# A change to a kernel

A Trainium2 kernel in raw Bass. Each change is traced through the code before it is run; then its result is given, and at the end why.

## The inputs

From the reference program:

~~~python
kernel_name = 'mk_early_fusion_d1_tok_img1024_r4_3e199c'
~~~

The reference program's inputs, by name, type and shape:

~~~text
x: float32 [32, 3, 96, 96]
txt: float32 [32, 128, 256]
L0_tok_W_lin: float32 [256, 768]
L0_tok_b_lin: float32 [256]
L0_tok_class_token: float32 [1, 1, 256]
L0_tok_position_embeddings: float32 [1, 37, 256]
L0_attn_Wq: float32 [256, 256]
L0_attn_bq: float32 [256]
L0_attn_Wk: float32 [256, 256]
L0_attn_bk: float32 [256]
L0_attn_Wv: float32 [256, 256]
L0_attn_bv: float32 [256]
L0_attn_Wp: float32 [256, 256]
L0_attn_bp: float32 [256]
L0_ffn_norm_weight: float32 [256]
L0_ffn_router_w: float32 [8, 256]
L0_ffn_router_b: float32 [8]
L0_ffn_fc1_w: float32 [8, 1024, 256]
L0_ffn_fc1_b: float32 [8, 1024]
L0_ffn_fc2_w: float32 [8, 256, 1024]
L0_ffn_fc2_b: float32 [8, 256]
~~~

## The kernel

This version passes the check below. Parts that the changes do not touch are left out, as marked.

~~~python
from contextlib import ExitStack
import numpy as np
import concourse.bass as bass
from concourse import mybir
F32 = mybir.dt.float32
F32R = mybir.dt.float32r
BF16 = mybir.dt.bfloat16
U32 = mybir.dt.uint32
I32 = mybir.dt.int32
ALU = mybir.AluOpType
ACT = mybir.ActivationFunctionType
AX = mybir.AxisListType
B, CH, IMG, PATCH = 32, 3, 96, 16
NP = (IMG // PATCH) ** 2
F = CH * PATCH * PATCH
D = 256
NTXT = 128
T = 1 + NP + NTXT
NH, HD = 16, 16
HC = 128 // HD
STEP = 4
TPAD = 168
S = TPAD // STEP * (STEP - 1)
TE = T + 1
NE, FF = 8, 1024
NTOK = B * T
CAP = NTOK // NE
# ... lines 28 to 31 left out
KD = D // 128
KFF = FF // 128
GB = 3
NG = -(-B // GB)
SEG = 128 // NE
SEGT = NTOK // SEG
A = 110
NA = CAP // A
NK = SEGT // A
NCOL = NK * NE * SEG
TPE = NK * SEG
NV = 5
HALF = CAP // 2
# ... lines 45 to 51 stand in the diff
HROWS = 112
PAIR = 2 * T
PADC = PAIR + 4
BIG0 = T - 128
SMALL = 65
SK = 28
XP = ((0, 1), (1, 4), (4, NG))
HP = ((0, 1), (1, 3), (3, 6), (6, NPAIR))
CF = {}
CB = {}
def _columns():
    f32, bf = {}, {}
    f32["ident"] = np.eye(128)
# ... lines 65 to 69 left out
    f32["same_expert"] = (p[:, None] // SEG == p[None, :] // SEG) * 1.0
    f32["earlier_seg"] = ((p[:, None] // SEG == p[None, :] // SEG) & (p[:, None] < p[None, :])) * 1.0
# ... lines 72 to 76 left out
    on_act = (i > NCAND - ONACT) * 0.5
    digits = [float(DIGIT ** (HALF_STEPS - 1 - t)) * -i + on_act for t in range(HALF_STEPS)]
    f32["cand_steps"] = np.broadcast_to(np.concatenate([d * TOP for d in digits] + digits), (128, STEPS * (NCAND + 1)))
    f32["cand_least"] = np.broadcast_to(np.where(i[1:] > NCAND - ONACT, 2.0 * CAP - NTOK, CAP), (128, NCAND))
    keys = np.array([s // (STEP - 1) * STEP + s % (STEP - 1) for s in range(S)])
    t = np.arange(T)
    m = np.where(keys[None, :] > t[:, None], NEG, 0.0)
    bf["ident_b"] = np.eye(128)
    bf["mask_big"] = np.tile(m[BIG0:, SK:], (1, 4))
    ms = np.zeros((128, NH * SK))
    ms[:BIG0] = np.tile(m[:BIG0, :SK], (1, NH))
    bf["mask_small"] = ms
    bf["iota"] = np.broadcast_to(np.arange(A), (128, A))
# ... lines 90 to 95 stand in the diff
        at = 0
        for name, a in cols.items():
            table[name] = (at, at + a.shape[1])
            at += a.shape[1]
        out.append(np.concatenate([np.asarray(a, np.float32) for a in cols.values()], axis=1).astype(dt))
    return out
def build(nc, xT, wl, h0, addrows, clsrows, minus, watt, vecs, rowv, w1, w2, const_f, const_b, out):
    ctx = ExitStack()
    with ctx:
        def sb(name, shape, dt=F32):
            return ctx.enter_context(nc.sbuf_tensor(name, shape, dt))
        def sem(name):
            return ctx.enter_context(nc.semaphore(name))
        xn_rows = nc.dram_tensor("xn_rows", (NTOK, D), F32, kind="Internal").ap()
# ... lines 110 to 117 left out
        vec_s = sb("vec_s", [128, 3 * KD + NE * KFF + KD * NE + NE * KD])
        bq_s, bk_s, bvT = [vec_s[:, i * KD:(i + 1) * KD] for i in range(3)]
        b1_s = vec_s[:, 3 * KD:3 * KD + NE * KFF].rearrange("p (e f) -> p e f", e=NE)
        rw_s = vec_s[:, 3 * KD + NE * KFF:3 * KD + NE * KFF + KD * NE].rearrange("p (k n) -> p k n", k=KD)
        b2_s = vec_s[:, 3 * KD + NE * KFF + KD * NE:].rearrange("p (e k) -> p e k", e=NE)
# ... lines 123 to 131 left out
        cnt, met = sb("cnt", [128, NCAND]), sb("met", [128, NCAND])
        digit, thr_s = sb("digit", [128, 1]), sb("thr_s", [128, 2])
        H = sb("H", [128, NT * D])
# ... lines 135 to 149 left out
        W1 = cut(H, 2, KD, FF)
        W2 = cut(H, 2, KFF, D)
        R_ARENA = sb("r_arena", [128, 8520])
        at[0] = 0
        xT_s = cut(R_ARENA, KF, B * NP)
# ... lines 155 to 164 left out
        h_raw = cut(R_ARENA, 4, HALF)
# ... lines 166 to 171 left out
        at[0] = NA * D + 4 * HALF
# ... lines 173 to 181 left out
        VAL = cut(R_ARENA, NCOL, NV + 1, dt=BF16)
# ... lines 183 to 210 left out
        xeT_hi, xeT_lo = sb("xeT_hi", [128, KD, CAP], F32R), sb("xeT_lo", [128, KD, CAP], F32R)
        W1_hi, W1_lo = sb("W1_hi", [128, KD, FF], F32R), sb("W1_lo", [128, KD, FF], F32R)
        W2_hi, W2_lo = sb("W2_hi", [128, KFF, D], F32R), sb("W2_lo", [128, KFF, D], F32R)
        hT_hi, hT_lo = sb("hT_hi", [128, KFF, CAP], F32R), sb("hT_lo", [128, KFF, CAP], F32R)
        ps_all = ctx.enter_context(nc.psum_tensor("ps_all", [128, 8, 512], F32))
        def bank(i):
            return ps_all[:, i, :]
        def v_rows(i, w, j):
            return V[:, i].rearrange("p w x -> p (w x)")[:, w * 272 - 16 * w + j * 32:w * 272 - 16 * w + j * 32 + 32]
        x_in = [sem(f"x_in{i}") for i in range(3)]
        h_in = [sem(f"h_in{i}") for i in range(4)]
        wl_in, add_in, cf_in, cb_in, w_in, vec_in, row_in = [sem(n) for n in (
            "wl_in", "add_in", "cf_in", "cb_in", "w_in", "vec_in", "row_in")]
        addend_ready = sem("addend_ready")
        cls_moved = [sem(f"cls_moved{i}") for i in range(3)]
        moved = [sem(f"moved{i}") for i in range(NPAIR)]
        emb_mm, emb_ready = sem("emb_mm"), sem("emb_ready")
        bvB_ready, bpe_done, bpe_ready = sem("bvB_ready"), sem("bpe_done"), sem("bpe_ready")
        pinit_done, minus_in, minus_set = sem("pinit_done"), sem("minus_in"), sem("minus_set")
        ln1_chain, ln1_stats, rs1_chain, rs1_ready, xn1_ready = [sem(n) for n in (
            "ln1_chain", "ln1_stats", "rs1_chain", "rs1_ready", "xn1_ready")]
        ln2_chain, ln2_stats, rs2_chain, rs2_ready, xc_ready, xn2_ready = [sem(n) for n in (
            "ln2_chain", "ln2_stats", "rs2_chain", "rs2_ready", "xc_ready", "xn2_ready")]
        bp_added, t1_done, xnT_ready, q_done, q_ready, k_done, k_ready, v_done, v_ready = [sem(n) for n in (
            "bp_added", "t1_done", "xnT_ready", "q_done", "q_ready", "k_done", "k_ready", "v_done", "v_ready")]
        q_hi_ready, k_hi_ready, rows_done, max_ready, mt_done, mT_ready = [sem(n) for n in (
            "q_hi_ready", "k_hi_ready", "rows_done", "max_ready", "mt_done", "mT_ready")]
        st_done, exp_done, causal_done, pv_done, rs_sum, yT_ready, proj_done, resid_ready = [sem(n) for n in (
            "st_done", "exp_done", "causal_done", "pv_done", "rs_sum", "yT_ready", "proj_done", "resid_ready")]
        t2_done, xn2T_ready, logit_done, logit_ready = [sem(n) for n in (
            "t2_done", "xn2T_ready", "logit_done", "logit_ready")]
        h_stored = sem("h_stored")
        qk_packed = [sem(f"qk_packed{i}") for i in range(3)]
        m_packed = [sem(f"m_packed{i}") for i in range(3)]
        passed = {eng: sem(f"passed_{n}") for n, eng in (("pool", nc.gpsimd), ("act", nc.scalar), ("dve", nc.vector),
                                                       ("pe", nc.tensor), ("sp", nc.sync))}
        xnK_ready = sem("xnK_ready")
        xn_stored = [sem("xn_stored0"), sem("xn_stored1")]
        sm_chain, sm_shift, sm_exp, probs_ready, pt_done, R_ready = [sem(n) for n in (
            "sm_chain", "sm_shift", "sm_exp", "probs_ready", "pt_done", "R_ready")]
        bits_split, cand_ready, cand_chain, digit_ready = [sem(n) for n in (
            "bits_split", "cand_ready", "cand_chain", "digit_ready")]
        cnt_ready, cnt_act, tot_done, thr_ready = [sem(n) for n in ("cnt_ready", "cnt_act", "tot_done", "thr_ready")]
        sl_chain, cnt2_ready, off_done, slots_ready, st_t_done = [sem(n) for n in (
            "sl_chain", "cnt2_ready", "off_done", "slots_ready", "st_t_done")]
        oh_ready, idx_done, tok_chain, tok_ready = [sem(n) for n in ("oh_ready", "idx_done", "tok_chain", "tok_ready")]
        gathered = sem("gathered")
        xet_done, xeT_ready, fc1_done, h_ready, fc2_done, y_ready = [sem(n) for n in (
            "xet_done", "xeT_ready", "fc1_done", "h_ready", "fc2_done", "y_ready")]
        scattered = sem("scattered")
        vals_ready, warm_set, warm_in, slot_chain, ohw_ready, idxw_done, wslot0_ready = [sem(n) for n in (
            "vals_ready", "warm_set", "warm_in", "slot_chain", "ohw_ready", "idxw_done", "wslot0_ready")]
        w1_in, w2_in = [sem("w1_in0"), sem("w1_in1")], [sem("w2_in0"), sem("w2_in1")]
        y_evac, yt_done = sem("y_evac"), sem("yt_done")
        w1_hi_ready, w1_split, w2_hi_ready, w2_split = [sem(n) for n in (
            "w1_hi_ready", "w1_split", "w2_hi_ready", "w2_split")]
        xe_hi_ready, gelu_done = sem("xe_hi_ready"), sem("gelu_done")
        def apart(eng):
            eng.sem_inc(passed[eng], 1)
        block = ctx.enter_context(nc.Block())
        ROUNDS = range(-4, B + 2)
        @block.sync
        def _(sp):
            cols = [slice(a * GB * NP, min(B, z * GB) * NP) for a, z in XP]
            def load_x(i):
                sp.dma_start(xT_s[:, :, cols[i]], xT[:, :, cols[i]]).then_inc(x_in[i], 16)
# ... lines 277 to 289 left out
            def pack(n):
# ... lines 291 to 296 left out
                for row, src in enumerate((q_hi, q_hi, q_lo)):
                    sp.dma_start(Qp[32 * row:32 * row + 32, i, :, :].bitcast(F32), src[:, h, :, :].bitcast(F32)).then_inc(qk_packed[i], 16)
                sp.wait_ge(k_ready, n + 1)
                for row, src in enumerate((k_hi, k_lo, k_hi)):
# ... lines 301 to 303 left out
            def pack_max(n):
                sp.wait_ge(mT_ready, n + 1)
                sp.dma_start(Qp[MROW:MROW + 2, n % 3, :, :].bitcast(F32), mT[0:NH, n % 2, :].bitcast(F32))\
                  .then_inc(m_packed[n % 3], 16)
# ... lines 308 to 329 left out
            move_embedded(3)
            load_h(3)
            for b in ROUNDS:
                n, u = divmod(b, 2)
                if 0 <= b + 2 < B:
                    pack(b + 2)
                if b == -1:
                    move_embedded(4)
                    move_embedded(5)
                    sp.wait_ge(h_in[2], 16)
                    sp.wait_ge(h_in[3], 16)
                    place_cls(3, NPAIR, 2)
                    move_embedded(6)
# ... lines 343 to 352 stand in the diff
            for e in range(2):
                sp.dma_start(W1[:, e, :, :], w1[e].rearrange("(k p) f -> p k f", p=128)).then_inc(w1_in[e], 16)
                sp.dma_start(W2[:, e, :, :], w2[e].rearrange("(k p) d -> p k d", p=128)).then_inc(w2_in[e], 16)
            def weights(e, u):
                sp.wait_ge(w1_split, KD * e - KD)
                apart(sp)
                sp.dma_start(W1[:, u, :, :], w1[e].rearrange("(k p) f -> p k f", p=128)).then_inc(w1_in[u], 16)
                sp.wait_ge(w2_split, KFF * e - KFF)
                apart(sp)
                sp.dma_start(W2[:, u, :, :], w2[e].rearrange("(k p) d -> p k d", p=128)).then_inc(w2_in[u], 16)
            with sp.Fori(1, NE // 2) as it:
                for u in range(2):
                    weights(2 * it + u, u)
            sp.wait_ge(scattered, 16 * NA * NE)
        @block.gpsimd
        def _(pool):
# ... lines 369 to 376 left out
            def rstd1(n):
                pool.wait_ge(ln1_stats, RT * n + RT)
                apart(pool)
                pool.tensor_scalar(vv[0:A, :], mv[0:A, :, 1], EPS, 1.0, ALU.add, ALU.mult).then_inc(rs1_chain, 1)
                pool.wait_ge(rs1_chain, n + 1)
                apart(pool)
                pool.tensor_tensor(rs[0:A, :], vv[0:A, :], kf("minus_half")[0:A], ALU.pow).then_inc(rs1_ready, 1)
            def add_bp(n):
                pool.wait_ge(xn1_ready, RT * n + RT)
                apart(pool)
                if n == 0:
                    pool.wait_ge(bpe_ready, 1)
                    apart(pool)
                for r in range(RT):
                    pool.tensor_tensor(H4[0:A, n, r, :], H4[0:A, n, r, :], bpe[0:A, :], ALU.add).then_inc(bp_added, 1)
            def scale2(p):
                pool.wait_ge(ln2_stats, RT * p + RT)
                apart(pool)
# ... lines 395 to 397 left out
                apart(pool)
                pool.tensor_tensor(rs2[0:A, :], vv2[0:A, :], kf("minus_half")[0:A], ALU.pow).then_inc(rs2_ready, 1)
            def norm_weight(p):
                if p >= 2:
                    pool.wait_ge(xn_stored[p % 2], 16 * (p // 2))
                    apart(pool)
                    pool.wait_ge(t2_done, 2 * p - 2)
                    apart(pool)
                if p == 0:
                    pool.wait_ge(row_in, 16)
                    apart(pool)
                for r in range(RT):
                    pool.wait_ge(xc_ready, RT * p + r + 1)
                    apart(pool)
                    pool.tensor_tensor(xn2[0:A, p % 2, r, :], xc[0:A, r, :], nw_s[0:A, :], ALU.mult)\
                        .then_inc(xn2_ready, 1)
            def keep_keys(n, u):
                if u == 0:
                    pool.wait_ge(xnT_ready, 2 * n + 2)
                    apart(pool)
                if n >= 2:
                    pool.wait_ge(v_done, 2 * n + u - 3)
                    apart(pool)
# ... lines 421 to 423 left out
            def zero_future(b, g):
                pool.wait_ge(exp_done, 4 * b + g + 1)
                apart(pool)
# ... lines 427 to 429 left out
            apart(pool)
            for b in ROUNDS:
                n, u = divmod(b, 2)
                has_s = 0 <= b < B
# ... lines 434 to 461 left out
            apart(pool)
# ... lines 463 to 467 left out
            apart(pool)
            pool.indirect_dma_start(xe[0:A, 0, :], None, xn_rows, bass.IndirectOffsetOnAxis(tok[0:A, 1, 0:1], 0),
                                    bounds_check=NTOK - 1).then_inc(warm_in, 16)
            for k in range(KD):
                pool.wait_ge(w1_hi_ready, k + 1)
                apart(pool)
                pool.tensor_tensor(W1_lo[:, k, :], W1[:, 0, k, :], W1_hi[:, k, :].bitcast(F32), ALU.subtract)\
                    .then_inc(w1_split, 1)
            for f in range(KFF):
                pool.wait_ge(w2_hi_ready, f + 1)
                apart(pool)
                pool.tensor_tensor(W2_lo[:, f, :], W2[:, 0, f, :], W2_hi[:, f, :].bitcast(F32), ALU.subtract)\
                    .then_inc(w2_split, 1)
            pool.wait_ge(warm_in, 16)
            def gather(e, u):
                pool.wait_ge(tok_ready, e + 1)
                apart(pool)
                for a in range(NA):
                    pool.indirect_dma_start(xe[0:A, a, :], None, xn_rows,
                                            bass.IndirectOffsetOnAxis(tok[0:A, u, a:a + 1], 0),
                                            bounds_check=NTOK - 1).then_inc(gathered, 16)
            rows_out = out.rearrange("b t d -> (b t) d")
            def scatter(e, u, again):
                for a in range(NA):
                    pool.wait_ge(y_ready, NA * e + a + 1)
                    apart(pool)
                    if again and a == 0:
                        pool.wait_ge(scattered, 16 * NA * e)
                        apart(pool)
                    pool.indirect_dma_start(rows_out, bass.IndirectOffsetOnAxis(tok[0:A, u, a:a + 1], 0),
                                            yw[0:A, a, :], None, bounds_check=NTOK - 1,
                                            compute_op=ALU.add).then_inc(scattered, 16)
            def regather(e, u):
                pool.wait_ge(xet_done, 4 * e)
                apart(pool)
                gather(e, u)
# ... lines 504 to 513 left out
        def _(act):
# ... lines 515 to 524 left out
            def copy_xnT(n):
                for c in range(KD):
# ... lines 527 to 530 left out
                    act.activation(xnT[:, n % 2, c, 0:PAIR], bank(7 - c)[:, 0:PAIR], ACT.Copy).then_inc(xnT_ready, 1)
            def copy_q(n):
# ... lines 533 to 535 left out
                for c in range(KD):
                    act.activation(q_hi[:, n % 2, c, :], bank(6)[:, c * TE:(c + 1) * TE], ACT.Identity,
                                   bias=bq_s[:, c:c + 1]).then_inc(q_hi_ready, 1)
            def copy_k(n):
                act.wait_ge(k_done, n + 1)
                for c in range(KD):
                    act.activation(k_hi[:, n % 2, c, :], bank(7)[:, c * S:(c + 1) * S], ACT.Identity,
                                   bias=bk_s[:, c:c + 1]).then_inc(k_hi_ready, 1)
            def copy_v(n):
# ... lines 545 to 547 left out
                act.activation(V[0:S, n % 3, :, 0:D].rearrange("p w (j x) -> p w j x", x=32)[:, :, :, 0:HD],
                               bank(6)[0:S, 0:D].rearrange("p (j w d) -> p w j d", w=2, d=HD), ACT.Copy)\
# ... lines 550 to 558 left out
            def copy_xn2T(p):
                for c in range(KD):
# ... lines 561 to 563 left out
                    act.activation(xn2T[:, c, :], bank(7 - c)[:, 0:PAIR], ACT.Copy).then_inc(xn2T_ready, 1)
# ... lines 565 to 569 left out
            for b in ROUNDS:
                n, u = divmod(b, 2)
                if 0 <= b + 2 < B:
                    copy_q(b + 2)
                if 0 <= b < B:
                    exps(b, 0)
                if 0 <= b + 2 < B:
                    copy_k(b + 2)
                if 0 <= b < B:
                    exps(b, 1)
                if 0 <= b + 2 < B:
                    copy_v(b + 2)
                if 0 <= b < B:
# ... lines 583 to 585 left out
                if 0 <= b < B:
                    exps(b, 3)
                if u == 1 and 0 <= n - 1 < NPAIR:
                    copy_xn2T(n - 1)
            act.wait_ge(sm_shift, 1)
            act.activation(L[0:A, :, :], L[0:A, :, :], ACT.Exp).then_inc(sm_exp, 1)
            act.activation(warm[:, :], kf("row"), ACT.Sign)
            steps_of = kf("cand_steps").rearrange("p (t c) -> p t c", c=NCAND + 1)
            for step in range(STEPS):
                if step % HALF_STEPS == 0:
                    act.wait_ge(R_ready, step // HALF_STEPS + 1)
                    here = steps_of[:, step]
                else:
                    act.wait_ge(cand_ready, step // HALF_STEPS * (HALF_STEPS - 1) + step % HALF_STEPS)
                    here = cand[:, step % 2]
# ... lines 601 to 628 stand in the diff
                    act.wait_ge(fc2_done, 4 * e + q + 1)
                    if e >= 1 and c == 0:
# ... lines 631 to 640 stand in the diff
                gelus(e)
                if e + 1 < NE:
                    high_W1(e + 1, (e + 1) % 2, 16 * ((e + 1) // 2) + 16)
                evacuate(e, range(0, 2))
                if e + 1 < NE:
                    high_xeT(e + 1, range(0, 2))
                evacuate(e, range(2, 3))
                if e + 1 < NE:
                    high_xeT(e + 1, range(2, 4))
                evacuate(e, range(3, 4))
        @block.tensor
        def _(pe):
            def embed(g):
                n = min(GB, B - g * GB) * NP
                for i, (a, z) in enumerate(XP):
# ... lines 656 to 698 left out
            def row_scores(n, i, free):
# ... lines 700 to 705 left out
                if i < 4:
                    rows, cols, pairs, at_row, mask = 128, S, range(2 * i, 2 * i + 2), BIG0, kb("mask_big")
                    masked = dst[0:rows, 0:4 * S].rearrange("p (h s) -> p h s", s=S)[:, :, SK:S]
                else:
                    rows, cols, pairs, at_row, mask = SMALL, SK, range(HC), 0, kb("mask_small")[0:SMALL]
# ... lines 711 to 713 left out
                for j, h in enumerate(pairs):
                    mm = pe.matmul(dst[0:rows, 2 * j * cols:2 * (j + 1) * cols].rearrange("p (w s) -> p w s", w=2),
                                   Qp[0:MROW, q, h, at_row:at_row + rows], Kp[0:MROW, q, h, :, 0:cols],
# ... lines 717 to 825 left out
            def round_of(b):
                n, u = divmod(b, 2)
                has_q, has_r, has_s = b + 2 < B, b + 1 < B, b < B
# ... lines 829 to 876 left out
            for b in range(0, B + 2):
# ... lines 878 to 880 left out
                mm = pe.transpose(bank(0)[:, r * A:(r + 1) * A], pr_t[0:A, r * 128:(r + 1) * 128], ident[0:A, 0:A])
            mm.then_inc(pt_done, 1)
            for step in range(STEPS):
                pe.wait_ge(cnt_act, ONACT * (step + 1))
                pe.wait_ge(cnt_ready, (NCAND - ONACT) * (step + 1))
                pe.matmul(bank(3)[:, 0:NCAND], kf("same_expert"), cnt[:, :], start=True, stop=True).then_inc(tot_done, 1)
            pe.wait_ge(cnt2_ready, 2)
            pe.matmul(bank(1)[:, 0:1], kf("same_expert"), tk[:, 2:3], start=True, stop=True)
            pe.matmul(bank(1)[:, 1:2], kf("earlier_seg"), tk[:, 3:4], start=True, stop=True).then_inc(off_done, 1)
            pe.wait_ge(cnt2_ready, 3)
            pe.matmul(bank(2)[:, 0:1], kf("earlier_seg"), tk[:, 5:6], start=True, stop=True).then_inc(off_done, 1)
            pe.wait_ge(slots_ready, 1)
            for k in range(NK):
# ... lines 894 to 901 stand in the diff
                mm.then_inc(idx_done, 1)
            def first_weights():
                pe.wait_ge(ohw_ready, 1)
                for i in range(TPE):
                    mm = pe.matmul(bank(4)[0:A, 0:(NV - 2) * NA], ONEB[0:A, i, :],
                                   RHW[0:A, i, :, :].rearrange("p v a -> p (v a)"),
                                   start=(i == 0), stop=(i == TPE - 1))
                mm.then_inc(idxw_done, 1)
            def slot_values(e, again):
                pe.wait_ge(oh_ready, (NK + 1) * (e + 1))
                if again:
                    pe.wait_ge(xeT_ready, 4 * e)
                for i in range(TPE):
                    mm = pe.matmul(bank(6)[0:A, 0:NV * NA], ONEB[0:A, i, :],
                                   RHS[0:A, i, :, :].rearrange("p v a -> p (v a)"),
# ... lines 917 to 952 stand in the diff
                    if j == 1:
                        pe.wait_ge(y_evac, 4 * e + c + 1)
                    elif e >= 1:
                        pe.wait_ge(y_ready, NA * (e - 1) + 5 + c)
                    cols = slice(j * HALF, (j + 1) * HALF)
                    terms = [(w, h, f) for f in range(KFF)
# ... lines 959 to 965 stand in the diff
                        mm = pe.matmul(bank(4 + c)[:, 0:HALF], w[:, f, c * 128:(c + 1) * 128], h[:, f, cols],
                                       start=(i == 0), stop=(i == len(terms) - 1))
                    mm.then_inc(fc2_done, 1)
            y_place = ((0, 0), (0, D), (1, 0), (4, 0), (4, D), (5, 0))
            def output_rows(e, tiles):
                for a in tiles:
                    at_bank, at_col = y_place[a]
                    if a % 3 == 0:
                        pe.wait_ge(y_evac, 4 * e + 2 * (a // 3) + 2)
                    for c in range(KD):
                        mm = pe.transpose(bank(at_bank)[0:A, at_col + c * 128:at_col + (c + 1) * 128],
                                          yS[:, c, a * A:(a + 1) * A], ident)
                    mm.then_inc(yt_done, 1)
            first_tokens()
# ... lines 980 to 993 stand in the diff
                fc2(e, range(2, 3))
                output_rows(e, range(0, 3))
                if e + 1 < NE:
                    expert_transposes(e + 1, range(2, 4))
                fc2(e, range(3, 4))
            output_rows(NE - 1, range(3, NA))
        @block.vector
        def _(dve):
            dve.wait_ge(add_in, 32)
            dve.tensor_tensor(add_s[0:GB * NP, 0, :], add_s[0:GB * NP, 0, :], add_s[0:GB * NP, 1, :], ALU.add)\
               .then_inc(addend_ready, 1)
            dve.tensor_tensor(cls_s[:, 0, :], cls_s[:, 0, :], cls_s[:, 1, :], ALU.add).then_inc(addend_ready, 1)
            dve.wait_ge(addend_ready, 2)
            def embedded(g):
                n = min(GB, B - g * GB) * NP
# ... lines 1009 to 1011 left out
            def stats(n, s, m, chain, ready):
                for r in range(RT):
                    dve.bn_stats(s[0:A, r, :], H4[0:A, n, r, :]).then_inc(chain, 1)
                for r in range(RT):
                    dve.wait_ge(chain, RT * n + r + 1)
                    apart(dve)
                    dve.bn_aggr(m[0:A, r, :], s[0:A, r, :]).then_inc(ready, 1)
            def normalise(n, dst, m, r, ready):
                for t in range(RT):
                    dve.tensor_scalar(dst[0:A, t, :], H4[0:A, n, t, :], m[0:A, t, 0:1], r[0:A, t:t + 1],
                                      ALU.subtract, ALU.mult).then_inc(ready, 1)
# ... lines 1023 to 1032 left out
            def ln2_stats_of(p):
                dve.wait_ge(resid_ready, RT * p + RT)
                apart(dve)
# ... lines 1036 to 1046 left out
            def low_parts(n, src, bias, hi, lo, width, hi_ready, ready):
                dve.wait_ge(hi_ready, 2 * n + 2)
                for c in range(KD):
                    ins = dve.scalar_tensor_tensor(lo[:, n % 2, c, :], src[:, c * width:(c + 1) * width],
                                                   bias[:, c:c + 1], hi[:, n % 2, c, :].bitcast(F32),
                                                   ALU.add, ALU.subtract)
# ... lines 1053 to 1082 left out
            def copy_logits(p):
                dve.wait_ge(logit_done, p + 1)
                bias = rb_s[0:A, :].rearrange("p (o e) -> p o e", o=1).to_broadcast([A, RT, NE])
                dve.tensor_tensor(L[0:A, RT * p:RT * p + RT, :],
                                  bank(7)[0:A, 0:RT * NE].rearrange("p (r e) -> p r e", r=RT), bias, ALU.add)\
                   .then_inc(logit_ready, 1)
            def round_of(b):
                n, u = divmod(b, 2)
                has_q, has_r, has_s, has_p = -2 <= b < B - 2, -1 <= b < B - 1, 0 <= b < B, 0 <= n - 1 < NPAIR
# ... lines 1092 to 1151 left out
            dve.tensor_tensor(L[0:A], L[0:A], top, ALU.subtract).then_inc(sm_shift, 1)
# ... lines 1153 to 1157 left out
            inv = SEL[0:A, 2 * NT:3 * NT].rearrange("p (s k o) -> p s k o", k=NK, o=1).to_broadcast([A, SEG, NK, NE])
            dve.tensor_tensor(pr_t[0:A, :].rearrange("p (k e s) -> p s k e", k=NK, e=NE),
                              L[0:A].rearrange("p (s k) e -> p s k e", k=NK), inv, ALU.mult).then_inc(probs_ready, 1)
# ... lines 1161 to 1168 left out
            def weight(step):
                return -float(DIGIT ** (HALF_STEPS - 1 - step % HALF_STEPS)) * (TOP if step < HALF_STEPS else 1.0)
            def search_step(step, keys):
                t = step % HALF_STEPS
                here = steps_of[:, step] if t == 0 else cand[:, step % 2]
                for c, scratch in enumerate((GT, EQ, CUM, SEL)):
                    dve.tensor_scalar(scratch[:, :], keys[:, :], here[:, 1 + c:2 + c], None, ALU.is_le,
                                      ALU.add, accum_out=cnt[:, c:c + 1]).then_inc(cnt_ready, 1)
                if step == 0:
# ... lines 1178 to 1182 left out
                elif t == 0:
                    base = steps_of[:, step + 1]
                else:
                    dve.tensor_scalar(cand_base[:, step % 2], steps_of[:, step + 1], here[:, 0:1], None, ALU.add)\
                       .then_inc(cand_chain, 1)
                    base = cand_base[:, step % 2]
                dve.wait_ge(tot_done, step + 1)
                dve.scalar_tensor_tensor(met[:, :], bank(3)[:, 0:NCAND], 1.0, kf("cand_least"), ALU.mult, ALU.is_ge,
                                         accum_out=digit[:, :]).then_inc(digit_ready, 1)
                dve.wait_ge(digit_ready, step + 1)
                if t == HALF_STEPS - 1:
                    i = step // HALF_STEPS
                    dve.scalar_tensor_tensor(thr_s[:, i:i + 1], digit[:, :], weight(step), base[:, 0:1],
                                             ALU.mult, ALU.add).then_inc(thr_ready, 1)
                    dve.wait_ge(thr_ready, i + 1)
                else:
                    if t > 0:
                        dve.wait_ge(cand_chain, step // HALF_STEPS * (HALF_STEPS - 2) + t)
                    dve.scalar_tensor_tensor(cand[:, (step + 1) % 2], digit[:, :].to_broadcast([128, NCAND + 1]),
                                             weight(step), base, ALU.mult, ALU.add).then_inc(cand_ready, 1)
                    dve.wait_ge(cand_ready, step // HALF_STEPS * (HALF_STEPS - 1) + t + 1)
            for step in range(HALF_STEPS):
                search_step(step, R)
            dve.wait_ge(bits_split, 3)
            dve.scalar_tensor_tensor(R[:, :], R[:, :], thr_s[:, 0:1], low_half[:, :], ALU.subtract, ALU.add)\
               .then_inc(R_ready, 1)
            dve.wait_ge(R_ready, 2)
            for step in range(HALF_STEPS, STEPS):
                search_step(step, R)
# ... lines 1212 to 1226 left out
            link(dve.tensor_tensor(tk[:, 4:5], tk[:, 8:9], tk[:, 7:8], ALU.subtract))
# ... lines 1228 to 1237 left out
            by_col = lambda ap: ap[0:A, :].rearrange("p (k e s) -> p k e s", k=NK, e=NE)
            vals = VAL[0:A, :, :].rearrange("p (k e s) v -> p v k e s", k=NK, e=NE)
            def slots(e):
                edges = kf("slot_edges")[0:A, :].rearrange("p (o i a) -> p o i a", o=1, i=1)\
                    .to_broadcast([A, NK, SEG, NA + 1])
                slot = by_col(pos_t)[:, :, e, :].rearrange("p k (s o) -> p k s o", o=1)\
                    .to_broadcast([A, NK, SEG, NA + 1])
                place = lambda ap: ap[0:A, :].rearrange("p (k s) -> p k s", k=NK)
                dve.tensor_tensor(GE[0:A].rearrange("p (k s) a -> p k s a", k=NK), slot, edges, ALU.is_ge)\
# ... lines 1247 to 1249 left out
                dve.tensor_tensor(INA[0:A], GE[0:A, :, 0:NA], GE[0:A, :, 1:NA + 1], ALU.subtract)\
# ... lines 1251 to 1255 left out
            def value_columns(e, dst, first, count, ready):
                inside = INA[0:A].rearrange("p (k s) a -> p k s a", k=NK)
                for v in range(count):
                    val = vals[:, first + v, :, e, :].rearrange("p k (s o) -> p k s o", o=1)\
                        .to_broadcast([A, NK, SEG, NA])
                    ins = dve.tensor_tensor(dst[0:A, :, v, :].rearrange("p (k s) a -> p k s a", k=NK), inside, val,
                                            ALU.mult)
                ins.then_inc(ready, 1)
            def one_hot_values(e):
# ... lines 1265 to 1267 left out
                value_columns(e, RHS, 0, NV, oh_ready)
            def one_hot_places(e, parts=range(NK)):
                iota = kb("iota")[0:A, :].rearrange("p (o a) -> p o a", o=1).to_broadcast([A, SEG, A])
                if e == 1:
                    dve.wait_ge(idxw_done, 1)
                for k in parts:
                    place = b_t[0:A, k * SEG:(k + 1) * SEG].rearrange("p (s o) -> p s o", o=1)\
                        .to_broadcast([A, SEG, A])
                    dve.tensor_tensor(ONEB[0:A, k * SEG:(k + 1) * SEG, :], place, iota, ALU.is_equal)\
                       .then_inc(oh_ready, 1)
            def gate_weights():
                link(dve.scalar_tensor_tensor(gate[0:A, :], pos_t[0:A, :], 0.0, pr_t[0:A, :], ALU.is_ge, ALU.mult))
                by_e = gate[0:A, :].rearrange("p (k e s) -> p k s e", k=NK, e=NE)
                link(dve.tensor_reduce(gsum[0:A, :].rearrange("p (k s) -> p k s", k=NK), by_e, AX.X, ALU.add))
                link(dve.tensor_scalar(gsum[0:A, :], gsum[0:A, :], 1e-9, None, ALU.max))
                link(dve.reciprocal(gsum[0:A, :], gsum[0:A, :]))
                inv = gsum[0:A, :].rearrange("p (k o s) -> p k o s", k=NK, o=1).to_broadcast([A, NK, NE, SEG])
                link(dve.tensor_tensor(by_col(wgt), by_col(gate), inv, ALU.mult))
                parts = VAL[0:A, :, :].rearrange("p c v -> p v c")
                for i in range(3):
                    link(dve.tensor_copy(parts[:, 2 + i], wgt[0:A, :]))
                    if i < 2:
                        link(dve.tensor_tensor(wgt[0:A, :], wgt[0:A, :], parts[:, 2 + i], ALU.subtract))
# ... lines 1291 to 1324 left out
                dve.tensor_copy(tok[0:A, u, :], tokf[0:A, u, :]).then_inc(tok_ready, 1)
            def weigh(e, u, tiles, again):
                for a in tiles:
                    at_bank, at_col = ((0, 0), (0, D), (1, 0), (4, 0), (4, D), (5, 0))[a]
                    dve.wait_ge(yt_done, NA * e + (2, 2, 3, 5, 5, 6)[a])
                    if again and a == 0:
                        dve.wait_ge(scattered, 16 * NA * e)
                    dve.tensor_scalar(yw[0:A, a, :], bank(at_bank)[0:A, at_col:at_col + D], wslot[0:A, u, a:a + 1],
                                      None, ALU.mult).then_inc(y_ready, 1)
            def low_W1(e, u, parts=range(KD)):
                for k in parts:
                    dve.wait_ge(w1_hi_ready, KD * e + k + 1)
                    dve.tensor_tensor(W1_lo[:, k, :], W1[:, u, k, :], W1_hi[:, k, :].bitcast(F32), ALU.subtract)\
# ... lines 1338 to 1380 stand in the diff
                low_xeT(e + 1, range(0, 2))
                if more:
                    one_hot_places(e + 2, range(0, 1))
                weigh(e, u, range(0, 3), again)
                low_xeT(e + 1, range(2, 4))
                if more:
                    one_hot_places(e + 2, range(1, NK))
            dve.wait_ge(h_stored, 16 * NPAIR)
            dve.wait_ge(vals_ready, 2)
            slots(0)
            value_columns(0, RHS, 0, 2, oh_ready)
            one_hot_places(0)
# ... lines 1393 to 1400 stand in the diff
            hidden(NE - 1, 1, 8 * NE, range(0, 1))
            weigh(NE - 2, 0, range(3, NA), True)
            hidden(NE - 1, 1, 8 * NE, range(1, KFF))
            dve.wait_ge(tok_chain, 4 * NE)
            weigh(NE - 1, 1, range(NA), True)
def kernel(**inputs):
    import concourse.bacc as _bacc
    from concourse.bass_utils import run_bass_kernel_spmd as _run
    a = {k: np.asarray(v) for k, v in inputs.items()}
    f4 = np.float32
    const_f, const_b = constants()
    perm = np.arange(D).reshape(HC // 2, KD, 2, HD).transpose(1, 2, 3, 0).reshape(D)
    minus = np.zeros((2, HC, 2, S), f4)
    for w in range(2):
        minus[w, :, w] = -1.0
    x = a["x"].reshape(B, CH, IMG // PATCH, PATCH, IMG // PATCH, PATCH)
    x = x.transpose(1, 3, 5, 0, 2, 4).reshape(KF, 128, B * NP).transpose(1, 0, 2)
    rows = lambda w: w.reshape(-1, 128, w.shape[-1]).transpose(1, 0, 2)
    cols = lambda v: v.reshape(-1, 128).T
    pos = a["L0_tok_position_embeddings"][0]
    h0 = np.zeros((B, T, D), f4)
# ... lines 1422 to 1427 left out
    arrays = {
# ... lines 1429 to 1436 left out
        "vecs": np.concatenate([cols(attn("bq")[perm]), cols(attn("bk")[perm]), cols(attn("bv")),
                                cols(a["L0_ffn_fc1_b"].reshape(-1)),
                                rows(a["L0_ffn_router_w"].T).reshape(128, -1), cols(a["L0_ffn_fc2_b"].reshape(-1))],
# ... lines 1440 to 1448 left out
    out = nc.dram_tensor("out", (B, T, D), F32, kind="ExternalOutput").ap()
# ... lines 1450 to 1452 left out
~~~

## The check

Each version is built for the chip and then run in the instruction-level simulator with its race detector on. The run must end, and the outputs must be finite and agree with the reference within bounds. A version can fail by a data race, a semaphore race, a deadlock, NaN or inf, wrong values, a read of memory that it has not written, or a refusal by the build. The simulator fills memory that was never written with NaN and refuses most reads of bytes that still belong to an earlier tile.

## Change 1, to the kernel above

~~~diff
--- before.py
+++ after.py
@@ -45,7 +45,7 @@
 STEPS, DIGIT, NCAND, ONACT = 10, 8, 7, 3
 HALF_STEPS = STEPS // 2
 TOP = 2.0 ** 16
-SV_AT, TOK_AT = 4, 6
+SV_AT, SV_AT_FIRST = 1, 4
 NPAIR = B // 2
 RT = 3
 NT = NPAIR * RT
@@ -90,6 +90,13 @@
     k, _, s = np.meshgrid(np.arange(NK), np.arange(NE), np.arange(SEG), indexing="ij")
     bf["tile_no"] = np.broadcast_to((s * NK + k).reshape(1, NCOL), (128, NCOL))
     return f32, bf
+def hidden_order(e):
+    if e == 0:
+        return [(f, j) for j in range(2) for f in range(KFF // 2)] + \
+               [(f, j) for f in range(KFF // 2, KFF) for j in range(2)]
+    return [(f, j) for f in range(KFF) for j in range(2)]
+def hidden_count(e, f, j):
+    return 16 * e + hidden_order(e).index((f, j)) + 1
 def constants():
     out = []
     for cols, table, dt in zip(_columns(), (CF, CB), (np.dtype("float32"), np.dtype("bfloat16"))):
@@ -343,10 +350,10 @@
                     move_embedded(7)
                 if 0 <= b < B - 8:
                     move_embedded(b + 8)
+                if 0 <= b + 1 < B:
+                    pack_max(b + 1)
                 if u == 1 and 0 <= n - 1 < NPAIR:
                     store_h(n - 1)
-                if 0 <= b + 1 < B:
-                    pack_max(b + 1)
                 if u == 1 and 0 <= n - 1 < NPAIR:
                     store_xn(n - 1)
             sp.wait_ge(h_stored, 16 * NPAIR)
@@ -601,28 +608,35 @@
                 for c in range(ONACT):
                     act.activation(SGN[:, c, :], R[:, :], ACT.Sign, bias=here[:, NCAND - ONACT + 1 + c:NCAND - ONACT + 2 + c],
                                    scale=-1.0, accum_out=cnt[:, NCAND - ONACT + c:NCAND - ONACT + c + 1]).then_inc(cnt_act, 1)
+                if 3 <= step < 3 + KD:
+                    k = step - 3
+                    act.wait_ge(w1_in[0], 16)
+                    act.activation(W1_hi[:, k, :], W1[:, 0, k, :], ACT.Copy).then_inc(w1_hi_ready, 1)
+                if 3 + KD <= step < 3 + KD + KFF // 2:
+                    act.wait_ge(w2_in[0], 16)
+                    for f in range(2 * (step - 3 - KD), 2 * (step - 3 - KD) + 2):
+                        act.activation(W2_hi[:, f, :], W2[:, 0, f, :], ACT.Copy).then_inc(w2_hi_ready, 1)
             def high_xeT(e, parts):
                 for i in parts:
+                    half, c = i // 2, i % 2
                     act.wait_ge(xet_done, 4 * e + i + 1)
-                    act.activation(xeT_hi[:, i // 2, (i % 2) * HALF:(i % 2 + 1) * HALF], bank(7 - i % 2)[:, 0:HALF],
+                    act.activation(xeT_hi[:, c, half * HALF:(half + 1) * HALF], bank(7 - c)[:, 0:HALF],
                                    ACT.Copy).then_inc(xe_hi_ready, 1)
             def high_W1(e, u, seen):
                 act.wait_ge(w1_in[u], seen)
                 for k in range(KD):
                     act.activation(W1_hi[:, k, :], W1[:, u, k, :], ACT.Copy).then_inc(w1_hi_ready, 1)
             def gelus(e):
-                for f in range(KFF):
-                    for j in range(2):
-                        n = 2 * f + j
-                        act.wait_ge(fc1_done, 16 * e + n + 1)
+                for n, (f, j) in enumerate(hidden_order(e)):
+                    act.wait_ge(fc1_done, 16 * e + n + 1)
+                    apart(act)
+                    if 16 * e + n >= 4:
+                        act.wait_ge(h_ready, 16 * e + n - 3)
                         apart(act)
-                        if 16 * e + n >= 4:
-                            act.wait_ge(h_ready, 16 * e + n - 3)
-                            apart(act)
-                        act.activation(hT_hi[:, f, j * HALF:(j + 1) * HALF], bank(n % 4)[:, 0:HALF], ACT.Gelu,
-                                       bias=b1_s[:, e, f:f + 1]).then_inc(gelu_done, 1)
-                        act.activation(h_raw[:, n % 4, :], bank(n % 4)[:, 0:HALF], ACT.Gelu,
-                                       bias=b1_s[:, e, f:f + 1]).then_inc(gelu_done, 1)
+                    act.activation(hT_hi[:, f, j * HALF:(j + 1) * HALF], bank(n % 4)[:, 0:HALF], ACT.Gelu,
+                                   bias=b1_s[:, e, f:f + 1]).then_inc(gelu_done, 1)
+                    act.activation(h_raw[:, n % 4, :], bank(n % 4)[:, 0:HALF], ACT.Gelu,
+                                   bias=b1_s[:, e, f:f + 1]).then_inc(gelu_done, 1)
             def evacuate(e, quarters):
                 for q in quarters:
                     j, c = q // 2, q % 2
@@ -631,10 +645,6 @@
                         act.wait_ge(yt_done, NA * (e - 1) + 3 * j + 3)
                     act.activation(yS[:, c, j * HALF:(j + 1) * HALF], bank(4 + c)[:, 0:HALF], ACT.Identity,
                                    bias=b2_s[:, e, c:c + 1]).then_inc(y_evac, 1)
-            high_W1(0, 0, 16)
-            act.wait_ge(w2_in[0], 16)
-            for f in range(KFF):
-                act.activation(W2_hi[:, f, :], W2[:, 0, f, :], ACT.Copy).then_inc(w2_hi_ready, 1)
             act.activation(warm[:, :], kf("row"), ACT.Gelu)
             high_xeT(0, range(4))
             for e in range(NE):
@@ -894,8 +904,9 @@
                 mm = pe.transpose(bank(5)[0:A, k * 128:(k + 1) * 128], POS[:, k * A:(k + 1) * A], ident)
             mm.then_inc(st_t_done, 1)
             def first_tokens():
-                pe.wait_ge(oh_ready, NK + 1)
                 for i in range(TPE):
+                    if i % SEG == 0:
+                        pe.wait_ge(oh_ready, 2 + i // SEG)
                     mm = pe.matmul(bank(6)[0:A, 0:2 * NA], ONEB[0:A, i, :],
                                    RHS[0:A, i, 0:2, :].rearrange("p v a -> p (v a)"),
                                    start=(i == 0), stop=(i == TPE - 1))
@@ -917,36 +928,37 @@
                                    start=(i == 0), stop=(i == TPE - 1))
                 mm.then_inc(idx_done, 1)
             def expert_transposes(e, parts=range(4)):
-                if 0 in parts:
-                    pe.wait_ge(gathered, 16 * NA * (e + 1))
                 for i in parts:
-                    c, half = i // 2, i % 2
+                    half, c = i // 2, i % 2
+                    if c == 0:
+                        pe.wait_ge(gathered, 16 * (NA * e + 3 * (half + 1)))
                     if i == 1:
                         pe.wait_ge(tok_ready, e + 1)
                     if i >= 2:
                         pe.wait_ge(xeT_ready, 4 * e + i - 1)
                     for a in range(3):
-                        mm = pe.transpose(bank(7 - half)[:, a * A:(a + 1) * A],
+                        mm = pe.transpose(bank(7 - c)[:, a * A:(a + 1) * A],
                                           xe[0:A, 3 * half + a, c * 128:(c + 1) * 128], ident[0:A, 0:A])
                     mm.then_inc(xet_done, 1)
             def fc1(e, parts):
                 if 0 in parts:
-                    pe.wait_ge(xeT_ready, 4 * e + 4)
+                    pe.wait_ge(xeT_ready, 4 * e + 2)
                     pe.wait_ge(w1_split, KD * e + KD)
-                for f in parts:
-                    for j in range(2):
-                        n = 2 * f + j
-                        if 16 * e + n >= 4:
-                            pe.wait_ge(h_ready, 16 * e + n - 3)
-                        if e >= 1 and n < 2:
-                            pe.wait_ge(y_ready, NA * (e - 1) + 2 + n)
-                        cols = slice(j * HALF, (j + 1) * HALF)
-                        terms = [(w, x, k) for k in range(KD)
-                                 for w, x in ((W1_hi, xeT_hi), (W1_hi, xeT_lo), (W1_lo, xeT_hi))]
-                        for i, (w, x, k) in enumerate(terms):
-                            mm = pe.matmul(bank(n % 4)[:, 0:HALF], w[:, k, f * 128:(f + 1) * 128], x[:, k, cols],
-                                           start=(i == 0), stop=(i == len(terms) - 1))
-                        mm.then_inc(fc1_done, 1)
+                for n in parts:
+                    f, j = hidden_order(e)[n]
+                    if 16 * e + n >= 4:
+                        pe.wait_ge(h_ready, 16 * e + n - 3)
+                    if e >= 1 and n < 2:
+                        pe.wait_ge(y_ready, NA * (e - 1) + 2 + n)
+                    if j == 1:
+                        pe.wait_ge(xeT_ready, 4 * e + 4)
+                    cols = slice(j * HALF, (j + 1) * HALF)
+                    terms = [(w, x, k) for k in range(KD)
+                             for w, x in ((W1_hi, xeT_hi), (W1_hi, xeT_lo), (W1_lo, xeT_hi))]
+                    for i, (w, x, k) in enumerate(terms):
+                        mm = pe.matmul(bank(n % 4)[:, 0:HALF], w[:, k, f * 128:(f + 1) * 128], x[:, k, cols],
+                                       start=(i == 0), stop=(i == len(terms) - 1))
+                    mm.then_inc(fc1_done, 1)
             def fc2(e, quarters):
                 for q in quarters:
                     j, c = q // 2, q % 2
@@ -959,7 +971,7 @@
                              for w, h in ((W2_hi, hT_hi), (W2_lo, hT_hi), (W2_hi, hT_lo))]
                     for i, (w, h, f) in enumerate(terms):
                         if q == 0 and i % 3 == 0:
-                            pe.wait_ge(h_ready, 16 * e + 2 * f + 1)
+                            pe.wait_ge(h_ready, hidden_count(e, f, 0))
                             pe.wait_ge(w2_split, KFF * e + f + 1)
                         if q == 2 and i == 0:
                             pe.wait_ge(h_ready, 16 * e + 16)
@@ -980,14 +992,14 @@
             first_weights()
             expert_transposes(0)
             for e in range(NE):
-                split = KFF if e == 0 else SV_AT
-                fc1(e, range(0, 1))
+                split = 2 * (SV_AT if e else SV_AT_FIRST)
+                fc1(e, range(0, 2))
                 if e >= 1:
                     output_rows(e - 1, range(3, NA))
-                fc1(e, range(1, split))
+                fc1(e, range(2, split))
                 if e + 1 < NE:
                     slot_values(e + 1, True)
-                fc1(e, range(split, KFF))
+                fc1(e, range(split, 2 * KFF))
                 fc2(e, range(0, 2))
                 if e + 1 < NE:
                     expert_transposes(e + 1, range(0, 2))
@@ -1338,43 +1350,46 @@
                        .then_inc(w1_split, 1)
             def low_xeT(e, parts=range(4)):
                 for i in parts:
-                    at_i = (slice(None), i // 2, slice((i % 2) * HALF, (i % 2 + 1) * HALF))
+                    half, c = i // 2, i % 2
+                    at_i = (slice(None), c, slice(half * HALF, (half + 1) * HALF))
                     dve.wait_ge(xe_hi_ready, 4 * e + i + 1)
-                    dve.tensor_tensor(xeT_lo[at_i], bank(7 - i % 2)[:, 0:HALF], xeT_hi[at_i].bitcast(F32),
+                    dve.tensor_tensor(xeT_lo[at_i], bank(7 - c)[:, 0:HALF], xeT_hi[at_i].bitcast(F32),
                                       ALU.subtract).then_inc(xeT_ready, 1)
+            def low_hidden(e, parts):
+                for n in parts:
+                    f, j = hidden_order(e)[n]
+                    cols = slice(j * HALF, (j + 1) * HALF)
+                    dve.wait_ge(gelu_done, 32 * e + 2 * n + 2)
+                    dve.tensor_tensor(hT_lo[:, f, cols], h_raw[:, n % 4, :], hT_hi[:, f, cols].bitcast(F32),
+                                      ALU.subtract).then_inc(h_ready, 1)
             def hidden(e, u, seen, parts):
                 if 0 in parts:
                     dve.wait_ge(w2_in[u], seen)
                 for f in parts:
-                    if e > 0:
-                        if f == 0:
-                            dve.wait_ge(fc2_done, 4 * e)
-                        dve.tensor_copy(W2_hi[:, f, :], W2[:, u, f, :]).then_inc(w2_hi_ready, 1)
-                    for j in range(2):
-                        n = 2 * f + j
-                        cols = slice(j * HALF, (j + 1) * HALF)
-                        dve.wait_ge(gelu_done, 32 * e + 2 * n + 2)
-                        dve.tensor_tensor(hT_lo[:, f, cols], h_raw[:, n % 4, :], hT_hi[:, f, cols].bitcast(F32),
-                                          ALU.subtract).then_inc(h_ready, 1)
-                    if e == 0:
-                        continue
+                    if f == 0:
+                        dve.wait_ge(fc2_done, 4 * e)
+                    dve.tensor_copy(W2_hi[:, f, :], W2[:, u, f, :]).then_inc(w2_hi_ready, 1)
+                    low_hidden(e, range(2 * f, 2 * f + 2))
                     dve.wait_ge(w2_hi_ready, KFF * e + f + 1)
                     dve.tensor_tensor(W2_lo[:, f, :], W2[:, u, f, :], W2_hi[:, f, :].bitcast(F32), ALU.subtract)\
                        .then_inc(w2_split, 1)
             def expert(e, u, seen, more, again):
                 v = 1 - u
                 if e == 0:
-                    for k in range(NK):
-                        hidden(0, 0, seen, range(2 * k, 2 * k + 2))
-                        one_hot_places(1, range(k, k + 1))
-                    hidden(0, 0, seen, range(2 * NK, KFF))
+                    one_hot_places(1, range(0, 1))
+                    low_hidden(0, range(0, 2))
+                    one_hot_places(1, range(1, 2))
+                    low_hidden(0, range(2, 5))
+                    one_hot_places(1, range(2, 3))
+                    low_hidden(0, range(5, 2 * SV_AT_FIRST + 2))
                     tokens(1, 1, again)
+                    low_hidden(0, range(2 * SV_AT_FIRST + 2, 2 * KFF))
                 else:
                     hidden(e, u, seen, range(0, 1))
                     weigh(e - 1, v, range(3, NA), e > 1)
-                    hidden(e, u, seen, range(1, TOK_AT))
+                    hidden(e, u, seen, range(1, SV_AT + 1))
                     tokens(e + 1, v, again)
-                    hidden(e, u, seen, range(TOK_AT, KFF))
+                    hidden(e, u, seen, range(SV_AT + 1, KFF))
                 low_W1(e + 1, v)
                 if more:
                     one_hot_values(e + 2)
@@ -1393,8 +1408,9 @@
             first_token_ids()
             gate_weights()
             value_columns(0, RHW, 2, NV - 2, ohw_ready)
+            low_xeT(0, range(0, 2))
             one_hot_values(1)
-            low_xeT(0)
+            low_xeT(0, range(2, 4))
             first_slot_weights()
             for e in range(NE - 1):
                 expert(e, e % 2, 16 * (e // 2) + 16, e + 2 < NE, e > 0)
~~~

### Trace

1. The diff, hunk by hunk.
   - Constants: `SV_AT, SV_AT_FIRST = 1, 4`; `TOK_AT` goes.
   - `hidden_order` and `hidden_count` are new; they touch fc1, gelu, low-part and fc2 counts.
   - SP: `pack_max(b + 1)` moves ahead of `store_h(n - 1)`.
   - ACT: the W1_hi and W2_hi copies of expert 0 move into search steps 3 to 8; `high_xeT` swaps half and c; `gelus` follows the order list.
   - PE `first_tokens`: `oh_ready` is awaited per group of 16 columns.
   - PE `expert_transposes`: new half/c order in banks 7 and 6, and `gathered` awaited at half totals. `fc1` takes n, not f; fc2 uses `hidden_count`; the main loop has new splits.
   - DVE: `low_xeT` order, new `low_hidden`, reordered `expert`, and `low_xeT(0)` split around `one_hot_values(1)`.

2. Numbers: T = 165, NTOK = 5280, CAP = 660, HALF = 330, A = 110, NA = 6, NK = 3, SEG = 16, TPE = 48, KD = 2, KFF = 8.

3. SP move. At b the queue now waits for `mT_ready >= b + 2` before storing pair n-1. Could the maximum depend on that store? The only printed waits on `h_stored` come after the rounds, on SP and DVE, and `norm_weight` on Pool waits for `xn_stored`, which already stood behind `pack_max`. No printed cycle arises.

4. ACT copies. Step 3 gives k = 0 and step 4 k = 1; steps 5, 6, 7, 8 give f = 0-1, 2-3, 4-5, 6-7, so all 2 + 8 increments occur. `w1_in[0] >= 16` and `w2_in[0] >= 16` each wait on one DMA, issued by SP after `h_stored`. The next load into slot 0 needs `w1_split >= 2` or `w2_split >= 8`, which Pool raises only after these high copies. The removed trailing copies took just the same waits with them. DVE's dropped `w2_in[0]` wait for expert 0 protects nothing, since `low_hidden` reads only `h_raw` and `hT_hi`.

5. `first_tokens`: i = 0 waits for 2 (values plus place group 0), i = 16 for 3, i = 32 for 4. These are DVE increments in the order values, k = 0, 1, 2, each on its producing instruction. The last count equals the old NK + 1 = 4.

6. Transposes, banks. i = 0: half 0, c 0, bank 7; i = 1: half 0, c 1, bank 6; i = 2: half 1, c 0, bank 7; i = 3: bank 6. ACT and DVE use the same `7 - c` and the same slice. i = 2 waits for `xeT_ready >= 4e + 1`, which follows the read of bank 7; i = 3 waits for 4e + 2. i = 1 keeps `tok_ready >= e + 1` for bank 6, where the slot values lie. Banks agree.

7. Transposes, data. `gather` issues, for a in 0..5, an indirect DMA into `xe[0:A, a, :]` with `.then_inc(gathered, 16)`, and no wait between the six. Before, PE waited for 16 * 6 * (e + 1), the total of everything issued; at e = 0 that is 96. Now i = 0 waits for `gathered >= 16 * (NA * e + 3 * (half + 1))`, 48 at e = 0, 144 at e = 1 and 720 at e = 7.
   Does 48 mean tiles 0, 1, 2 have landed? The Trainium skill's page "DMA: Bandwidth & Descriptors" says each of the 16 engines posts its own +1 when its share is done, that engines finish independently, and that with several DMAs in flight on one semaphore such a wait can pass on a later DMA's increments. Six gathers can post up to 96 in all. If one engine lags on tile 2, it has posted 2 while the other fifteen may have posted 6 each: 92 in all, above 48. The wait is met and `pe.transpose(... xe[0:A, 3 * half + a, ...])` reads tile 2 with rows still missing.
   Is there another line that orders it? For i = 0 no other wait precedes it. `tok_ready` for i = 1 speaks of the indices, before the gathers. `warm_in` is another semaphore and an earlier DMA. Pool waits for no gather before issuing the next. Nothing closes it. The second half's wait, 96 at e = 0, is a full total: the next gathers need `xet_done >= 4e` in `regather`.

8. The same weakness elsewhere? `add_in >= 32` and `scattered >= 16 * NA * e` are totals of all issued. The x, h, packing and weight loads have several semaphores. The half-way wait on `gathered` is the only one of its kind among the changed lines.

9. fc1 at e = 0. Order n = 0..3 is f = 0..3 with j = 0; n = 4..7 is f = 0..3 with j = 1; n = 8 is (4,0), n = 9 (4,1), n = 15 (7,1). n = 0 waits for `xeT_ready >= 2`, which covers half 0 for both c in the new order. n = 4 waits for 4. Bank n % 4 is reused behind `h_ready >= n - 3`. ACT waits for `fc1_done >= n + 1` with the same order and DVE for `gelu_done >= 2n + 2`; slots match.
   fc2 with q = 0 needs j = 0 of f: `hidden_count` gives 1, 2, 3, 4, 9, 11, 13, 15, correct. q = 2 waits for 16.

10. Deadlock at e = 0. PE issues n = 0..7, then `slot_values(1)` wants `oh_ready >= 8`. DVE gives values (5), then place 0, hidden 0-1, place 1, hidden 2-4, place 2 (8). PE n = 7 needs `h_ready >= 4`, given among hidden 2-4. Hidden 5..9 then needs fc1 n = 8, 9, which stand behind `slot_values(1)` on PE, already released. `tokens(1)` follows. No cycle.
    Expert 1: PE does n = 0, 1, output rows 3..5, `slot_values(2)`, then n = 2 on. DVE does f = 0, weighs tiles 3..5, then f = 1, then tokens. The places for expert 2 were made in `expert(0)`. Expert 7: `split` = 2, no slot values, DVE's tail wants f = 0 first; `w2_in[1] >= 64` matches four loads.

11. Startup order on DVE. `low_xeT(0, range(0, 2))` needs `xe_hi_ready` 1 and 2, hence transposes 0 and 1, behind `first_weights`, released by `ohw_ready` just before. `first_token_ids` precedes, giving `tok_ready`. The waits inside `one_hot_values` are left out. Bank 4 with the first weights is protected because fc2(0) needs `h_ready` from DVE after `first_slot_weights`.

12. Weighing. The counts, banks and ordering of the other changes close. The half total on `gathered` does not: different increments can satisfy that wait, those of tiles 3 to 5 in place of tiles 0 to 2. The first appearance is at expert 0, before `expert_transposes` i = 0. The immediate fault is the semaphore wait itself; the data race on `xe` is its consequence, so the forecast is a semaphore race, with a data-race report as the nearest alternative. A checker that treats DMAs of one queue as completing in order would let it through, which leaves some chance of a pass.

Verdict before the run: it fails with a semaphore race (chance of passing: 14 in 100).

### Result

The version failed with a semaphore race.

~~~text
SemaphoreRace: PE (I-7977) waits for semaphore $218 gathered >= 48, which can be met by Pool (I-1736) (incremented it to 16), Pool (I-1739) (incremented it to 32), Pool (I-1742) (incremented it to 48) and also by Pool (I-1745) (incremented it to 64), Pool (I-1748) (incremented it to 80), Pool (I-1751) (incremented it to 96): on hardware the wait may pass after either.
~~~

## Trying a fix

Step 7 found this fault: PE I-7977 is the wait at 48. Pool I-1736, I-1739 and I-1742 are tiles 0 to 2; I-1745, I-1748 and I-1751 are tiles 3 to 5. Each half needs its own semaphore, so that each wait is a full total.

~~~diff
--- before.py
+++ after.py
@@ -262,5 +262,5 @@
             "sl_chain", "cnt2_ready", "off_done", "slots_ready", "st_t_done")]
         oh_ready, idx_done, tok_chain, tok_ready = [sem(n) for n in ("oh_ready", "idx_done", "tok_chain", "tok_ready")]
-        gathered = sem("gathered")
+        gathered = [sem("gathered0"), sem("gathered1")]
         xet_done, xeT_ready, fc1_done, h_ready, fc2_done, y_ready = [sem(n) for n in (
             "xet_done", "xeT_ready", "fc1_done", "h_ready", "fc2_done", "y_ready")]
@@ -493,5 +493,5 @@
                     pool.indirect_dma_start(xe[0:A, a, :], None, xn_rows,
                                             bass.IndirectOffsetOnAxis(tok[0:A, u, a:a + 1], 0),
-                                            bounds_check=NTOK - 1).then_inc(gathered, 16)
+                                            bounds_check=NTOK - 1).then_inc(gathered[a // 3], 16)
             rows_out = out.rearrange("b t d -> (b t) d")
             def scatter(e, u, again):
@@ -932,5 +932,5 @@
                     half, c = i // 2, i % 2
                     if c == 0:
-                        pe.wait_ge(gathered, 16 * (NA * e + 3 * (half + 1)))
+                        pe.wait_ge(gathered[half], 16 * 3 * (e + 1))
                     if i == 1:
                         pe.wait_ge(tok_ready, e + 1)
~~~

Each half counts 48 per expert, and `regather` issues the next gathers only after `xet_done >= 4 * e`, hence after both waits. No foreign increment can then meet either wait. The risks are one more semaphore, a left-out line that still uses `gathered` as a single semaphore, and a second fault in the many reordered lines that this one hid. Chance of passing: 84 in 100.

The patched version passed the check.

The pass confirms that two full totals of 48 per expert satisfy the race detector; the patched version was not run on a chip. The patch cures the fault: the wait for the first half can no longer be met by tiles 3 to 5. It costs one semaphore and keeps the half-way start. That `regather` makes every later call was taken from left-out lines. No other printed line uses `gathered`.

## Why change 1 failed

The Trainium skill's page "DMA: Bandwidth & Descriptors" decides the case: each engine posts its +1 independently, so with several DMAs in flight on one semaphore a partial sum does not say which have landed. Before the change, PE's single wait was for the sum of everything issued, 16 * 6 * (e + 1), which is sound.

A chip could give wrong values too: `pe.transpose` may read rows of `xe` that have not landed. The same page reports stale reads on trn2 from this pattern, gone once each in-flight buffer had its own semaphore.

The trace in hindsight. Step 7 decided it, and its forecast of the failing wait holds. Step 12's doubt whether the checker would take DMAs of one queue to complete in order is settled: it does not. The patched version keeps the reordered transposes, the hidden order and the startup changes, and it passed with them. Steps 3 and 11 rest partly on left-out lines, among them the bodies of `store_h`, `store_xn`, `first_token_ids` and `first_slot_weights`, and the waits in `one_hot_values`. The trace named no second fault apart from the `xe` data race that follows from the same wait, and the run of the patched version showed none.

To carry over. When a wait counts only some of a semaphore's increments, as here where one wait for a whole batch of DMAs is split into waits for parts of it, check whether the increments that it does not count are ordered after the wait or after the counted ones. If they are ordered after neither, the partial count proves nothing about the first part. Then give each part its own semaphore, or hold the later DMAs back until the wait has passed or the earlier ones have landed.
